# A change to a kernel

A Trainium2 kernel in raw Bass. Each change is traced through the code before it is run; then its result is given, and at the end why.

## The inputs

The reference program's inputs, by name, type and shape:

~~~text
x: float32 [4, 256, 512]
ctx_4096: float32 [4, 1601, 512]
L0_xattn_Wq: float32 [512, 512]
L0_xattn_Wk: float32 [512, 128]
L0_xattn_Wv: float32 [512, 128]
L0_xattn_Wo: float32 [512, 512]
L0_ffn_gate_w: float32 [16, 512]
L0_ffn_u: float32 [896, 512]
L0_ffn_g: float32 [896, 512]
L0_ffn_d: float32 [512, 896]
~~~

## The kernel

This version passes the check below. Parts that the changes do not touch are left out, as marked.

~~~python
from contextlib import ExitStack
import concourse.bass as bass
from concourse import mybir
F32 = mybir.dt.float32
F32R = mybir.dt.float32r
U32 = mybir.dt.uint32
ACT = mybir.ActivationFunctionType
ALU = mybir.AluOpType
AX = mybir.AxisListType
P = 128
B, S, D = 4, 256, 512
SK = 1601
C = D // P
HEADS, KV, HD = 32, 8, 16
REP = HEADS // KV
# ... lines 16 to 24 left out
FOUR = 4
E, INTER = 16, 56
F = E * INTER
FC = F // P
EPS = 1e-5
CONSTS = 9
PARTS = ((0, 0), (0, 1), (1, 0))
ZROW, MROW = 64, 96
SROWS = MROW + 2
KB = 1024
AT_IDENT, AT_EPS, AT_NUMBERS = 0, KB // 2, KB // 2 + 64
AT_ATT = KB
AT_WO = 33 * KB
# ... lines 38 to 43 stand in the diff
AT_GATE = 181 * KB
AT_WO_PARTS = 185 * KB
AT_GATE_RAW = 201 * KB
AT_EXPAND = 204 * KB
# ... lines 48 to 52 left out
def k_base(nc):
    return (nc.sbuf_base + 63) // 64 * 64
def product(pe, out, lhsT, rhs, chunks, first=True, last=True, between=None):
    steps = [(p, q, c) for p, q in PARTS for c in chunks]
    for i, (p, q, c) in enumerate(steps):
        mm = pe.matmul(out, lhsT(p, c), rhs(q, c), start=first and i == 0,
                       stop=last and i == len(steps) - 1)
        if between and (i + 1) % len(chunks) == 0:
# ... lines 61 to 67 stand in the diff
            size *= n
        t = nc.alloc_sbuf_tensor_at(name, shape, dt, offset=base[0])
        base[0] += (size + 63) // 64 * 64
        return t
# ... lines 72 to 81 stand in the diff
    mean_var = sb("mean_var", [P, 8, 2], F32)
# ... lines 83 to 89 stand in the diff
    w_loaded = [sem(f"w_loaded{i}") for i in range(3)]
    w_ready = sem("w_ready")
    w_hi_done = sem("w_hi_done")
    id_zero = sem("id_zero")
    id_ready = sem("id_ready")
    tok_loaded = [sem(f"tok_loaded{i}") for i in range(2)]
# ... lines 96 to 101 left out
    turned = sem("turned")
    turn_hi = sem("turn_hi")
    turn_lo = sem("turn_lo")
    kq_ready = sem("kq_ready")
    kq_hi = sem("kq_hi")
    kq_lo = sem("kq_lo")
# ... lines 108 to 111 left out
    v_free = sem("v_free")
    consts = sem("consts")
# ... lines 114 to 116 left out
    def tiles(r):
        return 4 if r < 3 else 1
    def rows(r):
# ... lines 120 to 125 stand in the diff
        for u in range(2):
            sp.dma_start(tok[u][:], x_tok[512 * u:512 * u + 512, :].rearrange("(t p) d -> p t d", p=P)
                         ).then_inc(tok_loaded[u], 16)
# ... lines 129 to 132 left out
        def load(b, r):
            if isinstance(b, int) and b == 0 and r < 2:
                sp.wait_ge(turned, 4 * (r + 1))
            elif r < 2:
                sp.wait_ge(turned, first_tile(b - 1, r + 2) + tiles(r + 2))
            else:
                sp.wait_ge(turned, first_tile(b, r - 2) + 4)
            src = k.ctx[bass.ds(b, 1), 512 * r:512 * r + P * (tiles(r) - 1) + rows(r), :]
            sp.dma_start(tok[r % 2][0:rows(r), 0:tiles(r), :],
                         src.rearrange("o (t p) d -> p (o t) d", p=rows(r))).then_inc(tok_loaded[r % 2], 16)
        def store_k(b, r):
            sp.wait_ge(kq_lo, QU + 4 * b + r + 1)
            n = P * (tiles(r) - 1) + rows(r)
# ... lines 146 to 148 left out
        def store_q(u):
            for m in range(C):
                sp.wait_ge(kq_lo, 4 * u + m + 1)
# ... lines 152 to 155 left out
        load(0, 0)
        load(0, 1)
        store_q(0)
        load(0, 2)
        store_q(1)
        load(0, 3)
        store_k(0, 0)
        def batch(b):
            for r in range(4):
                load(b, r)
                if r < 3:
                    store_k(b - 1, r + 1)
            store_k(b, 0)
        with sp.Fori(1, B - 1) as b:
# ... lines 170 to 177 stand in the diff
        for r in range(1, 4):
            store_k(B - 1, r)
    def gpsimd(pool):
        nc.gpsimd.memset(k.ident[:], 0.0).then_inc(id_zero, 1)
        pool.wait_ge(id_zero, 1)
        nc.gpsimd.affine_select(out=k.ident[:], in_=k.ident[:], compare_op=ALU.not_equal, fill=1.0, base=0,
                                pattern=[[-1, P]], channel_multiplier=1).then_inc(id_ready, 1)
        for i, (lo, hi) in enumerate(((0, D), (D, D + P), (D + P, D + 2 * P))):
            pool.wait_ge(w_loaded[i], 16)
            nc.gpsimd.tensor_copy(w[0][:, :, lo:hi], wraw[:, :, lo:hi]).then_inc(w_hi_done, 1)
            pool.wait_ge(w_hi_done, i + 1)
# ... lines 189 to 195 stand in the diff
        for i in range(2):
            nc.gpsimd.memset(band[i][:], 0.5).then_inc(consts, 1)
        pool.wait_ge(consts, 4)
        for i in range(2):
            nc.gpsimd.affine_select(out=band[i][:], in_=band[i][:], compare_op=ALU.is_ge, fill=0.0,
                                    base=INTER * E * i, pattern=[[1, F]], channel_multiplier=-INTER
                                    ).then_inc(consts, 1)
            pool.wait_ge(consts, 5 + 2 * i)
            nc.gpsimd.affine_select(out=band[i][:], in_=band[i][:], compare_op=ALU.is_ge, fill=0.0,
                                    base=INTER - 1 - INTER * E * i, pattern=[[-1, F]], channel_multiplier=INTER
                                    ).then_inc(consts, 1)
            pool.wait_ge(consts, 6 + 2 * i)
        nc.gpsimd.tensor_tensor(k.expand[0:2 * E, :], band[0][:], band[1][:], ALU.add).then_inc(consts, 1)
    def tensor(pe):
        early = iter(range(UNITS))
        def row():
# ... lines 212 to 223 stand in the diff
                for c in range(C):
                    mm = pe.transpose(turn_bank[bank_no(r, j)][:, P * c:P * c + np_],
                                      tok[r % 2][0:np_, j, P * c:P * (c + 1)], k.ident[0:np_, 0:np_])
                mm.then_inc(turned, 1)
                if between and j % 2 == 1:
                    between()
        def turn_x(u):
            for j in range(4):
                t = 4 * u + j
                pe.wait_ge(ln_done, t + 1)
                if t >= 3:
                    pe.wait_ge(turn_lo, t - 2)
                for c in range(C):
                    mm = pe.transpose(turn_bank[t % 3][:, P * c:P * (c + 1)], tok[u][:, j, P * c:P * (c + 1)], k.ident[:])
                mm.then_inc(turned, 1)
        def q_of(u):
            pe.wait_ge(turn_lo, 4 * (u + 1))
            pe.wait_ge(w_ready, 1)
            for m in range(C):
                n = 4 * u + m
                if n >= 2:
# ... lines 245 to 256 stand in the diff
            pe.wait_ge(vt_copied, 4 * b + r + 1)
            pe.wait_ge(v_free, 4 * b + r + 1)
            for j in range(n):
                mm = pe.transpose(v_bank[0:np_, P * j:P * (j + 1)], vT[:, P * j:P * j + np_], k.ident[:])
            mm.then_inc(v_ready, 1)
        pe.wait_ge(id_ready, 1)
# ... lines 263 to 279 stand in the diff
        act.sem_inc(v_free, 1)
        def turn_part(slot, j, t, np_, bank):
            act.wait_ge(turned, t + 1)
            src = turn_bank[bank].rearrange("p (c n) -> p c n", c=C)[:, :, 0:np_]
            nc.scalar.activation(tokT[slot][0][:, :, P * j:P * j + np_], src, ACT.Copy).then_inc(turn_hi, 1)
# ... lines 285 to 296 stand in the diff
                n = 4 * u + m
                act.wait_ge(kq_ready, n + 1)
# ... lines 299 to 309 stand in the diff
            act.wait_ge(v_ready, 4 * b + r + 1)
            dst = k.v[0:np_, bass.ds(2 * b, 2), 4 * r:4 * r + n, :].rearrange("p h t d -> p t h d")
            src = v_bank[0:np_, 0:P * n].rearrange("p (t h d) -> p t h d", t=n, h=2)
            nc.scalar.activation(dst, src, ACT.Copy).then_inc(v_free, 1)
        act.wait_ge(eps_ready, 1)
        for u in range(2):
            act.wait_ge(var_ready, 4 * (u + 1))
            nc.scalar.activation(std[:, 4 * u:4 * u + 4], mean_var[:, 4 * u:4 * u + 4, 1], ACT.Sqrt,
                                 bias=k.eps[:]).then_inc(std_ready, 1)
# ... lines 319 to 334 stand in the diff
            dve.wait_ge(turn_hi, t + 1)
            src = turn_bank[bank].rearrange("p (c n) -> p c n", c=C)[:, :, 0:np_]
            hi, lo = (tokT[slot][p][:, :, P * j:P * j + np_] for p in range(2))
            nc.vector.tensor_tensor(lo, src, hi.bitcast(F32), ALU.subtract).then_inc(turn_lo, 1)
        early = iter(range(UNITS))
        def row():
# ... lines 341 to 348 stand in the diff
        def kq_part(n, slot, cols):
            dve.wait_ge(kq_hi, n + 1)
            nc.vector.tensor_tensor(out[slot][1][:, 0:cols], kq_bank[slot][:, 0:cols],
                                    out[slot][0][:, 0:cols].bitcast(F32), ALU.subtract).then_inc(kq_lo, 1)
# ... lines 353 to 359 stand in the diff
            dve.wait_ge(tok_loaded[u], 16)
            for j in range(4):
                nc.vector.bn_stats(stats[:, 4 * u + j, :], tok[u][:, j, :]).then_inc(stats_ready, 1)
# ... lines 363 to 368 left out
            for j in range(4):
                nc.vector.tensor_scalar(tok[u][:, j, :], tok[u][:, j, :], mean_var[:, 4 * u + j, 0:1],
                                        rstd[:, 4 * u + j:4 * u + j + 1], ALU.subtract, ALU.mult
                                        ).then_inc(ln_done, 1)
        for u in range(2):
# ... lines 374 to 391 stand in the diff
    k.all_stored, k.all_v, k.all_kq = 32 * (QU // 2 + 2 * B), 4 * B, QU + 4 * B
    return Programs(sync, gpsimd, tensor, scalar, vector)
def attend(nc, k):
    base = [k_base(nc) + AT_WORK]
    def sb(name, shape, dt):
        size = 4
        for n in shape[1:]:
            size *= n
        t = nc.alloc_sbuf_tensor_at(name, shape, dt, offset=base[0])
        base[0] += (size + 63) // 64 * 64
        return t
    def sem(name):
        return k.sem(name)
    ks, qs = [None] * FOUR, [None] * FOUR
    def operands(i):
        ks[i] = sb(f"ks{i}", [P, SK], F32R)
        qs[i] = sb(f"qs{i}", [P, QC], F32R)
    operands(0)
    piece_max = [sb(f"piece_max{i}", [P, UNITS], F32) for i in range(2)]
# ... lines 411 to 418 stand in the diff
    operands(3)
    vg = [sb(f"vg{i}", [P, TILES, 2 * HD], F32) for i in range(2)]
    probs = [sb(f"probs{i}", [P, QC], F32) for i in range(FOUR)]
    pv = [sb(f"pv{i}", [P, S], F32) for i in range(2)]
    sums = sb("sums", [P, FOUR * QC // P], F32)
    inv_sums = sb("inv_sums", [P, FOUR * QC // P], F32)
    inv = sb("inv", [P, 2, S], F32)
    att = sb("att", [P, 2, S], F32)
    tick = sb("tick", [P, 1], F32)
# ... lines 428 to 434 stand in the diff
    fixed_rows = sem("fixed_rows")
    loaded = [sem(f"qk_loaded{i}") for i in range(FOUR)]
    max_loaded = [sem(f"max_loaded{i}") for i in range(FOUR)]
# ... lines 438 to 441 left out
    scores_ready = sem("scores_ready")
# ... lines 443 to 448 left out
    inv_ready = sem("inv_ready")
    inv_stored = sem("inv_stored")
    inv_loaded = sem("inv_loaded")
# ... lines 452 to 458 stand in the diff
    TURNS = GROUPS // FOUR
# ... lines 460 to 465 stand in the diff
    def units(part):
        return range(UNITS * part // TILES, UNITS * (part + 1) // TILES)
    def row_steps(g, i, t, last):
# ... lines 469 to 477 left out
    def index(g, step, last=False):
        if step == "max":
            return (UNITS + 1) * (g + 1) + (2 if not last else -1)
        if isinstance(g, int) and g == 0:
            return step
# ... lines 483 to 489 stand in the diff
            for u in units(part):
                if u == 3:
                    do(0, 0, "max")
                do(1, 1, u)
    W_UNITS = 3 * FC + 1
    def raw_blocks(n):
        m = n % FC
        if n < 2 * FC:
            return [(k.g_raw, k.u_raw)[n // FC][:, m, P * c:P * (c + 1)] for c in range(C)]
        if n < 3 * FC:
            return [d_raw[:, c, P * m:P * (m + 1)] for c in range(C)]
        return [gate_raw[:, P * c:P * (c + 1)] for c in range(C)]
    def turned_home(n):
        m = n % FC
        if n < 2 * FC:
            return (k.gT_full, k.uT_full)[n // FC][:, :, P * m:P * (m + 1)]
        if n < 3 * FC:
            return k.dT_full[:, m, :].rearrange("p (c n) -> p c n", c=C)
        return k.gateT[0][:, :, 0:E]
    def width(n):
        return P if n < 3 * FC else E
    def turned_bank(n):
        return k.bank[:, n % 4, 0:C * width(n)]
    def turn_slots(last):
        return [divmod(s, TILES) for s in range(1, FOUR * TILES + (0 if last else 1))]
    def stage1_done(engine):
        engine.wait_ge(k.v_done, k.all_v)
        engine.wait_ge(k.v_free, k.all_v + 1)
        engine.wait_ge(k.kq_lo, k.all_kq)
        for i in range(2):
            engine.wait_ge(k.stored[i], k.all_stored)
    def fix_rows(pool, i):
        nc.gpsimd.memset(ks[i][ZROW:MROW, :].bitcast(F32), 0.0).then_inc(fixed_rows, 1)
        nc.gpsimd.memset(ks[i][MROW:SROWS, :].bitcast(F32), 1.0).then_inc(fixed_rows, 1)
        nc.gpsimd.memset(qs[i][ZROW:MROW, :].bitcast(F32), 0.0).then_inc(fixed_rows, 1)
        pool.wait_ge(fixed_rows, 3 * (i + 1))
# ... lines 526 to 532 stand in the diff
        for p in range(2):
            nc.gpsimd.memset(k.gateT[p][:, :, E:].bitcast(F32), 0.0).then_inc(fixed_rows, 1)
        def copy(h, i):
            for rows, t0, t1 in ((P, 0, TILES - 1), (LAST, TILES - 1, TILES)):
                src = k.v[0:rows, bass.ds(h + i // FOUR, 1), t0:t1, HD * (i % FOUR):HD * (i % FOUR + 1)]
                nc.gpsimd.tensor_copy(vg[i % 2][0:rows, t0:t1, 0:HD],
                                      src.rearrange("p o t d -> p (o t) d")).then_inc(v_ready, 1)
        def after():
            nc.gpsimd.tensor_tensor(tick[:], k.eps[:], k.eps[:], ALU.add)
        def divide(h):
# ... lines 543 to 550 left out
            after()
            nc.gpsimd.tensor_tensor(here[1], att[:], here[0].bitcast(F32), ALU.subtract).then_inc(att_lo, 1)
        pool.sem_inc(att_ready, 1)
        pool.sem_inc(att_lo, 1)
# ... lines 555 to 561 stand in the diff
                                ).then_inc(wo_lo, 1)
        def copy_next(h, i):
            pool.wait_ge(pv_done, TILES * (FOUR * h + i + 1))
            copy(h, i + 2)
# ... lines 566 to 576 left out
    def load(sp, h, i):
        g = FOUR * h + i
        for part in range(2):
            sp.dma_start(ks[i][2 * HD * part:2 * HD * (part + 1), :].bitcast(F32),
                         k.k_dram[part, bass.ds(HD * g, HD), :].partition_broadcast(2)
                         ).then_inc(loaded[i], 16)
            src = k.q_dram[part, bass.ds(REP * HD * g, REP * HD), :].rearrange("(h d) q -> d h q", h=REP)
            for row in (HD * part, HD * (part + 2)):
                sp.dma_start(qs[i][row:row + HD, :].bitcast(F32).rearrange("d (h q) -> d h q", h=REP),
                             src).then_inc(loaded[i], 16)
    def sync(sp):
        def put_max(g, i, last=False):
            sp.wait_ge(rows_free, index(g, "max", last) + 1 + 3)
            for n, src in enumerate((max_hi, max_lo)):
                row = MROW + n
                sp.dma_start(qs[i % FOUR][row:row + 1, :].bitcast(F32).rearrange("o (j q) -> o j q", j=NQ),
                             src[i % 2][:].bitcast(F32)).then_inc(max_loaded[i % FOUR], 16)
        def put_pv(h, i):
            sp.wait_ge(pv_free, FOUR * h + i + 2)
            for j in range(REP):
                row = 64 * (i % 2) + HD * j
                sp.dma_start(k.att[1][row:row + HD, bass.ds(2 * h + i // 2, 1), :].bitcast(F32)
# ... lines 599 to 609 left out
        def replicate(h):
            sp.wait_ge(inv_ready, h + 2)
            sp.wait_ge(att_ready, h + 1)
            sp.dma_start(k.inv_dram.rearrange("(a n) (b q) -> (a n b) q", a=2, b=8), inv_sums[:]
                         ).then_inc(inv_stored, 16)
            sp.wait_ge(inv_stored, 16 * (h + 1))
            for c in range(2):
# ... lines 617 to 623 stand in the diff
        load(sp, 0, 3)
        sp.dma_start(k.wo_raw[:], k.wo.rearrange("(c p) n -> p c n", p=P)).then_inc(wo_loaded, 16)
        put_max(0, 0)
        def group(h, i, first):
            put_max(FOUR * h + i + 1, i + 1)
            sp.wait_ge(scores_ready, TILES * (FOUR * h + i + 1))
            load(sp, h + 1, i)
# ... lines 631 to 650 left out
        replicate(TURNS - 1)
        sp.wait_ge(inv_loaded, 32 * TURNS)
    def rows_step_pe(pe, g, i, step, last=False):
# ... lines 654 to 668 stand in the diff
        pe.matmul(bank[:, 0:PIECE], qs[i % FOUR][0:MROW, P * j:P * (j + 1)],
                  ks[i % FOUR][0:MROW, STARTS[piece]:STARTS[piece] + PIECE],
                  start=True, stop=True).then_inc(rows_ready, 1)
    def tensor(pe):
        def rows_step(g, i, step, last=False):
            rows_step_pe(pe, g, i, step, last)
# ... lines 675 to 694 left out
        def slot(h, i, t, last):
            scores(h, i, t)
            for g, ii, step in row_steps(FOUR * h + i, i, t, last):
                rows_step(g, ii, step, last and ii == FOUR - 1)
            p_v(h, *divmod(TILES * i + t - 1, TILES))
        def turn_weights(n):
            for at, loaded_sem, count in ((0, k.gu_loaded, 32), (2 * FC, d_loaded, 16), (3 * FC, gate_loaded, 16)):
# ... lines 702 to 708 stand in the diff
            mm.then_inc(turned, 1)
        weights = iter(range(W_UNITS))
        def row_and_weights(g, i, step):
            n = next(weights, None)
# ... lines 713 to 726 stand in the diff
        with pe.Fori(0, TURNS - 1) as h:
            for i, t in turn_slots(False):
                slot(h, i, t, False)
        for i, t in turn_slots(True):
            slot(TURNS - 1, i, t, True)
        p_v(TURNS - 1, FOUR - 1, TILES - 1)
    def scalar(act):
        act.sem_inc(pv_free, 1)
# ... lines 735 to 744 stand in the diff
            nc.scalar.activation(probs[s % FOUR][0:keys(t), :], score_bank[s % 2][0:keys(t), :], ACT.Exp,
                                 scale=HD ** -0.5).then_inc(probs_ready, 1)
        def take_pv(h, i):
# ... lines 748 to 765 left out
    def rows_step_dve(dve, g, i, step, last=False):
        bank, n = bank_of(g, step), index(g, step, last)
        dve.wait_ge(rows_ready, n + 1)
        if step == "max":
            nc.vector.tensor_copy(max_hi[i % 2][:], bank[0:NQ, 0:P]).then_inc(max_split, 1)
            dve.wait_ge(max_split, g + 1)
            nc.vector.tensor_tensor(max_lo[i % 2][:], bank[0:NQ, 0:P], max_hi[i % 2][:].bitcast(F32),
                                    ALU.subtract).then_inc(rows_free, 1)
            return
        nc.vector.tensor_reduce(piece_max[i % 2][:, step:step + 1], bank[:, 0:PIECE], AX.X, ALU.max
                                ).then_inc(rows_free, 1)
        if step == UNITS - 1:
            dve.wait_ge(rows_free, n + 1 + 3)
            nc.vector.tensor_reduce(neg_max[i % 2][:], piece_max[i % 2][:].rearrange("p (j c) -> p j c", c=PIECES),
                                    AX.X, ALU.max, negate=True).then_inc(max_ready, 1)
# ... lines 781 to 793 stand in the diff
            for i, t in turn_slots(False):
                for g, ii, step in row_steps(FOUR * h + i, i, t, False):
                    rows_step(g, ii, step)
                if (i, t) == (0, 8):
                    invert(dve, h)
        for i, t in turn_slots(True):
            for g, ii, step in row_steps(FOUR * (TURNS - 1) + i, i, t, True):
                rows_step(g, ii, step, ii == FOUR - 1)
# ... lines 802 to 805 left out
        for i, (w, parts) in enumerate(((k.gT_full, k.gT), (k.uT_full, k.uT), (k.dT_full, k.dT))):
# ... lines 807 to 810 left out
            nc.vector.tensor_tensor(parts[1][:], w[:], parts[0][:].bitcast(F32), ALU.subtract).then_inc(w_lo, 1)
# ... lines 812 to 814 left out
    k.load, k.fix_rows, k.rows_step_pe, k.rows_step_dve, k.rows_free = load, fix_rows, rows_step_pe, rows_step_dve, rows_free
    k.invert_last = lambda dve: invert(dve, TURNS)
    return Programs(sync, gpsimd, tensor, scalar, vector)
def mix(nc, k):
    def sem(name):
        return k.sem(name)
# ... lines 821 to 823 left out
    def tiny(name, shape, dt=F32, where="small"):
# ... lines 825 to 827 left out
        t = k.at(name, shape, room[where], dt)
# ... lines 829 to 833 left out
    logits, top_logit = tiny("logits", [P, NT, E]), tiny("top_logit", [P, NT, 8])
    exps, total, inv_total = tiny("exps", [P, NT, E]), tiny("total", [P, NT]), tiny("inv_total", [P, NT])
    prob, top, top_at = tiny("prob", [P, NT, E]), tiny("top", [P, NT, 8]), tiny("top_at", [P, NT, 8], U32)
    two, inv_two = tiny("two", [P, NT]), tiny("inv_two", [P, NT])
    share, at_f = tiny("share", [P, NT, 2]), tiny("at_f", [P, NT, 2])
    w1, w2, w = (tiny(f"w_{n}", [P, NT, E], where="more") for n in ("first", "second", "both"))
    wparts = tiny("wparts", [P, NT, 2 * E], where="more")
    assert room["small"] <= AT_TURNED and room["more"] <= AT_EXPAND
    ltT = k.at("ltT", [E, B * S], AT_ATT)
    wo_bank = [k.bank[:, i, :] for i in range(T)]
    turn_bank = [k.bank[:, 2 + i, :] for i in range(2)]
    lt_bank = [k.bank[:, 4 + i, 0:S] for i in range(2)]
    logit_bank = k.bank[:, 3, 0:NT * E]
    wt_bank = k.bank[:, 6:8, :].rearrange("p b n -> p (b n)")
# ... lines 848 to 854 left out
    turned = sem("xn_turned")
    turn_hi, turn_lo = sem("xn_hi"), sem("xn_lo")
# ... lines 857 to 860 left out
    step = sem("router_step")
# ... lines 862 to 867 left out
    def tensor(pe):
        def project_out(t):
# ... lines 870 to 874 left out
            product(pe, wo_bank[t % 2], lambda p, c: k.att[p][:, C * b + c, col:col + P],
                    lambda p, c: k.wo_part[p][:, c, :], range(C)).then_inc(wo_ready, 1)
        def turn(t):
            pe.wait_ge(xn_ready, t + 1)
            if t >= 2:
                pe.wait_ge(turn_lo, t - 1)
            for c in range(C):
                mm = pe.transpose(turn_bank[t % 2][:, P * c:P * (c + 1)], xn[t % 2][:, P * c:P * (c + 1)],
                                  k.ident[:])
            mm.then_inc(turned, 1)
        def logits_of(b):
            pe.wait_ge(turn_lo, T * (b + 1))
# ... lines 887 to 891 left out
            product(pe, lt_bank[b % 2], lambda p, c: k.gateT[p][:, c, :],
                    lambda p, c: k.xnT[p][:, c, S * b:S * (b + 1)], range(C)).then_inc(lt_ready, 1)
# ... lines 894 to 903 left out
        for b in range(B):
            pe.wait_ge(lt_copied, b + 1)
            for t in range(T * b, T * (b + 1)):
                mm = pe.transpose(logit_bank[:, E * t:E * (t + 1)], ltT[:, P * t:P * (t + 1)], k.ident[0:E, 0:E])
# ... lines 908 to 912 left out
        for t in range(NT):
            mm = pe.transpose(wt_bank[0:2 * E, P * t:P * (t + 1)], wparts[:, t, :], k.ident[:])
        mm.then_inc(wt_turned, 1)
    def scalar(act):
# ... lines 917 to 920 left out
        for t in range(NT):
            if t + 1 < NT:
                std_of(t + 1)
            act.wait_ge(turned, t + 1)
            nc.scalar.activation(k.xnT[0][:, :, P * t:P * (t + 1)],
                                 turn_bank[t % 2].rearrange("p (c n) -> p c n", c=C), ACT.Copy
                                 ).then_inc(turn_hi, 1)
            b = t // T - 1
            if b >= 0 and t % T == 0:
                act.wait_ge(lt_ready, b + 1)
                nc.scalar.activation(ltT[:, S * b:S * (b + 1)], lt_bank[b % 2][0:E, :], ACT.Copy
# ... lines 932 to 934 left out
        nc.scalar.activation(ltT[:, S * b:S * (b + 1)], lt_bank[b % 2][0:E, :], ACT.Copy).then_inc(lt_copied, 1)
# ... lines 936 to 941 left out
        nc.scalar.activation(k.wT[0:2 * E, :], wt_bank[0:2 * E, :], ACT.Copy).then_inc(wt_ready, 1)
    def vector(dve):
        dve.wait_ge(k.x_loaded, 16)
        dve.wait_ge(k.consts, CONSTS)
# ... lines 946 to 955 left out
        def normalise(t):
# ... lines 957 to 959 left out
            if t >= 2:
                dve.wait_ge(turned, t - 1)
            V.tensor_scalar(xn[t % 2][:], k.res[:, t, :], mean_var[:, t, 0:1], rstd[:, t:t + 1], ALU.subtract,
                            ALU.mult).then_inc(xn_ready, 1)
        def split(t):
# ... lines 965 to 968 left out
            hi, lo = (k.xnT[p][:, :, P * t:P * (t + 1)] for p in range(2))
            V.tensor_tensor(lo, turn_bank[t % 2].rearrange("p (c n) -> p c n", c=C), hi.bitcast(F32),
                            ALU.subtract).then_inc(turn_lo, 1)
# ... lines 972 to 987 left out
        def over(column):
            return column.broadcast_to([P, NT, E])
# ... lines 990 to 993 left out
        V.tensor_tensor(logits[:], logits[:], over(top_logit[:, :, 0:1]), ALU.subtract).then_inc(less_top, 1)
# ... lines 995 to 1012 left out
        numbers = k.expert_no[:].unsqueeze(1).broadcast_to([P, NT, E])
# ... lines 1014 to 1021 left out
        mark(V.tensor_copy(wparts[:, :, 0:E].bitcast(F32R), w[:]))
        marked()
        V.tensor_tensor(wparts[:, :, E:], w[:], wparts[:, :, 0:E], ALU.subtract).then_inc(w_split, 1)
    k.wt_ready = wt_ready
    return Programs(None, gpsimd, tensor, scalar, vector)
def experts(nc, k):
    def sem(name):
        return k.sem(name)
    T = S // P
    h = [k.at(f"h_{n}", [P, FC, S], AT_ATT + 7 * KB * i, F32R) for i, n in enumerate(("hi", "lo"))]
    work = AT_ATT + 14 * KB
    BANK = (0, 1, 0, 1, 0, 1, 2)
    tanh = [k.at(f"tanh{i}", [P, S], work + KB * i) for i in range(3)]
    gated = k.at("gated", [P, S], work + 3 * KB)
    gated_up = k.at("gated_up", [P, S], work + 4 * KB)
    full = [k.at(f"h_full{i}", [P, S], work + KB * (5 + i)) for i in range(3)]
    gu_bank = [k.bank[:, i, :] for i in range(3)]
    share_bank = [k.bank[:, 3 + i, 0:S] for i in range(3)]
    down_bank = [k.bank[:, 6 + t, :] for t in range(T)]
# ... lines 1041 to 1051 left out
    def turn_slots():
        return [divmod(s, FC) for s in range(2, FC + 2)]
# ... lines 1054 to 1060 left out
    def gate_up(pe, b, m):
        for i, w in enumerate((k.gT, k.uT)):
            product(pe, gu_bank[BANK[m]][:, S * i:S * (i + 1)], lambda p, c: w[p][:, c, P * m:P * (m + 1)],
                    lambda p, c: k.xnT[p][:, c, bass.ds(S * b, S)], range(C))
    def tensor(pe):
        def first(b, m):
            n = FC * b + m
            if not isinstance(n, int) or n >= 2:
# ... lines 1069 to 1072 left out
        def second(b, m):
            pe.wait_ge(h_ready, FC * b + m + 1)
            if m == 0:
                pe.wait_ge(down_free, b + 1)
            for t in range(T):
                mm = product(pe, down_bank[t], lambda p, c: h[p][:, c, P * t:P * (t + 1)],
                             lambda p, c: k.dT[p][:, c, :], [m], first=m == 0, last=m == FC - 1)
            if m == FC - 1:
                mm.then_inc(down_ready, 1)
        pe.wait_ge(k.wt_ready, 1)
        pe.wait_ge(k.consts, CONSTS)
        first(0, 0)
        first(0, 1)
        with pe.Fori(0, B - 1) as b:
            for i, m in turn_slots():
                first(b + i, m)
                second(b, FC * i + m - 2)
        for i, m in turn_slots():
            if i == 0:
                first(B - 1, m)
            second(B - 1, FC * i + m - 2)
    def scalar(act):
        def gate(b, m):
            act.wait_ge(gu_ready, FC * b + m + 1)
            nc.scalar.activation(tanh[BANK[m]][:], gu_bank[BANK[m]][:, 0:S], ACT.Tanh, scale=0.5
                                 ).then_inc(tanh_ready, 1)
        def hi_part(b, m):
            act.wait_ge(full_ready, FC * b + m + 1)
# ... lines 1101 to 1104 left out
        with act.Fori(0, B - 1) as b:
            for i, m in turn_slots():
                gate(b + i, m)
                hi_part(b + (FC * i + m - 1) // FC, (m - 1) % FC)
        for m in range(2, FC):
            gate(B - 1, m)
            hi_part(B - 1, m - 1)
        hi_part(B - 1, FC - 1)
    def vector(dve):
        dve.sem_inc(down_free, 1)
        V = nc.vector
        def gate(b, m):
            n, i = FC * b + m, BANK[m]
# ... lines 1118 to 1124 left out
        def lo_part(b, m):
            dve.wait_ge(h_hi, FC * b + m + 1)
            V.tensor_tensor(h[1][:, m, :], full[BANK[m]][:], h[0][:, m, :].bitcast(F32), ALU.subtract
# ... lines 1128 to 1138 left out
        with dve.Fori(0, B - 1) as b:
            for i, m in turn_slots():
                gate(b + i, m)
                lo_part(b + (FC * i + m - 1) // FC, (m - 1) % FC)
            output(b)
        for m in range(2, FC):
            gate(B - 1, m)
            lo_part(B - 1, m - 1)
        lo_part(B - 1, FC - 1)
# ... lines 1148 to 1150 left out
def build(nc, x, ctx_4096, wq, wk, wv, wo, gate_w, u, g, d, y):
    with ExitStack() as ctx:
        k = Plan()
        k.x, k.ctx, k.wq, k.wk, k.wv, k.wo, k.gate_w, k.u, k.g, k.d, k.y = x, ctx_4096, wq, wk, wv, wo, gate_w, u, g, d, y
        psum = ctx.enter_context(nc.psum_tensor("psum", [P, 8, 512], F32))
        k.bank = psum
        fixed = k_base(nc)
        def at(name, shape, offset, dt=F32):
            return nc.alloc_sbuf_tensor_at(name, shape, dt, offset=fixed + offset)
        k.at = at
        k.ident = at("ident", [P, P], AT_IDENT)
        k.eps = at("eps", [P, 1], AT_EPS)
        k.expert_no = at("expert_no", [P, E], AT_NUMBERS)
        k.g_raw, k.u_raw = (at(f"{n}_raw", [P, FC, D], AT_ATT + 14 * KB * i) for i, n in enumerate(("g", "u")))
        k.att = [at(f"att_{n}", [P, B * C, S], AT_ATT + 16 * KB * i, F32R) for i, n in enumerate(("hi", "lo"))]
        k.wo_raw = at("wo_raw", [P, C, D], AT_WO)
        k.wo_part = [at(f"wo_{n}", [P, C, D], AT_WO_PARTS + 8 * KB * i, F32R) for i, n in enumerate(("hi", "lo"))]
        shapes = [P, C, F], [P, C, F], [P, FC, D]
        k.gT_full, k.uT_full, k.dT_full = (at(f"{n}T_full", shape, AT_TURNED + 14 * KB * i)
                                           for i, (n, shape) in enumerate(zip("gud", shapes)))
        k.gT, k.uT, k.dT = ([at(f"{n}T_{p}", shape, start + 14 * KB * i, F32R)
                             for p, start in (("hi", AT_V), ("lo", AT_TURNED))]
                            for i, (n, shape) in enumerate(zip("gud", shapes)))
        k.gateT = [at(f"gateT_{n}", [P, C, P], AT_GATE + 2 * KB * i, F32R) for i, n in enumerate(("hi", "lo"))]
        k.expand = at("expand", [P, F], AT_EXPAND, F32R)
        k.res = at("res", [P, B * S // P, D], AT_RES)
        k.xnT = [at(f"xnT_{n}", [P, C, B * S], AT_XN + 16 * KB * i, F32R) for i, n in enumerate(("hi", "lo"))]
        k.wT = at("wT", [P, B * S], AT_WT, F32R)
        k.v = at("v", [P, 2 * B, TILES, REP * HD], AT_V)
        k.k_dram = nc.dram_tensor("k_parts", [2, GROUPS * HD, SK], F32, kind="Internal").ap()
        k.q_dram = nc.dram_tensor("q_parts", [2, B * D, S], F32, kind="Internal").ap()
        k.sums_dram, k.inv_dram = (nc.dram_tensor(n, [FOUR * REP, S], F32, kind="Internal").ap()
                                   for n in ("sums", "inv_sums_dram"))
        k.sem = lambda name: ctx.enter_context(nc.semaphore(name))
# ... lines 1185 to 1189 left out
        def _(sp):
# ... lines 1191 to 1194 left out
        def _(pool):
# ... lines 1196 to 1199 left out
        def _(pe):
# ... lines 1201 to 1203 left out
        def _(act):
# ... lines 1205 to 1207 left out
        def _(dve):
# ... lines 1209 to 1213 left out
def kernel(**inputs):
# ... lines 1215 to 1224 left out
    for i, (shape, dtype) in enumerate(_OUTS):
# ... lines 1226 to 1231 left out
~~~

## The check

Each version is built for the chip and then run in the instruction-level simulator with its race detector on. The run must end, and the outputs must be finite and agree with the reference within bounds. A version can fail by a data race, a semaphore race, a deadlock, NaN or inf, wrong values, a read of memory that it has not written, or a refusal by the build. The simulator fills memory that was never written with NaN and refuses most reads of bytes that still belong to an earlier tile.

## Change 1, to the kernel above

~~~diff
--- before.py
+++ after.py
@@ -38,6 +38,7 @@
 AT_TURNED = 41 * KB
 AT_V = 83 * KB
 AT_WORK = 109 * KB
+AT_EARLY_END = AT_WORK + 23 * KB
 AT_RES = AT_WORK + 17 * KB
 AT_XN = AT_RES + 16 * KB
 AT_WT = AT_XN + 32 * KB
@@ -61,7 +62,7 @@
             between()
     return mm
 def project(nc, k):
-    base = [k_base(nc) + AT_WORK]
+    base = [k_base(nc) + AT_EARLY_END]
     def sb(name, shape, dt):
         size = 4
         for n in shape[1:]:
@@ -72,10 +73,10 @@
     def sem(name):
         return k.sem(name)
     wraw = sb("wraw", [P, C, D + 2 * P], F32)
-    base[0] += KB
     w = [sb(f"w{n}", [P, C, D + 2 * P], F32R) for n in ("hi", "lo")]
     tok = [sb(f"tok{i}", [P, 4, D], F32) for i in range(2)]
-    tokT = [[sb(f"tokT{n}{i}", [P, C, 4 * P], F32R) for n in ("hi", "lo")] for i in range(2)]
+    tokT = [[k.at(f"tokT{n}{i}", [P, C, 4 * P], AT_TURNED + 8 * KB * (2 * i + j), F32R)
+             for j, n in enumerate(("hi", "lo"))] for i in range(2)]
     out = [[sb(f"out{n}{i}", [P, 4 * P], F32R) for n in ("hi", "lo")] for i in range(2)]
     vT = k.at("vT", [P, 4 * P], AT_WO - 2 * KB)
     stats = sb("stats", [P, 8, 6], F32)
@@ -83,7 +84,7 @@
     std = sb("std", [P, 8], F32)
     rstd = sb("rstd", [P, 8], F32)
     assert base[0] - k_base(nc) <= AT_EXPAND
-    band = [k.at(f"band{i}", [2 * E, F], AT_TURNED + 4 * KB * i) for i in range(2)]
+    band = [k.at(f"band{i}", [2 * E, F], AT_TURNED + 32 * KB + 4 * KB * i) for i in range(2)]
     turn_bank = [k.bank[:, i, :] for i in range(3)]
     kq_bank = [k.bank[:, 4 + i, :] for i in range(2)]
     vt_bank, v_bank = k.bank[:, 6, :], k.bank[:, 7, :]
@@ -120,6 +121,9 @@
         return P if r < 3 else LAST
     def bank_no(r, j):
         return (4 * r + j) % 3
+    FIRST_TILES, LAST_TILE = range(3), range(3, 4)
+    def following(b, r):
+        return b + (r + 1) // 4, (r + 1) % 4
     def first_tile(b, r):
         return X_TILES + TILES * b + 4 * r
     def sync(sp):
@@ -170,8 +174,8 @@
             batch(b)
         for i in range(2):
             sp.wait_ge(stored[i], 32 * (QU // 2 + 2))
-        sp.wait_ge(w_ready, 3)
-        k.load(sp, 0, 0)
+        for i in range(2):
+            k.load(sp, 0, i)
         batch(B - 1)
         for raw, w_dram in ((k.g_raw, k.g), (k.u_raw, k.u)):
             sp.dma_start(raw[:], w_dram.rearrange("(m p) d -> p m d", p=P)).then_inc(k.gu_loaded, 16)
@@ -189,7 +193,8 @@
             nc.gpsimd.tensor_tensor(w[1][:, :, lo:hi], wraw[:, :, lo:hi], w[0][:, :, lo:hi].bitcast(F32),
                                     ALU.subtract).then_inc(w_ready, 1)
         pool.wait_ge(w_ready, 3)
-        k.fix_rows(pool, 0)
+        for i in range(2):
+            k.fix_rows(pool, i)
         nc.gpsimd.memset(k.expand[:].bitcast(F32), 0.0).then_inc(consts, 1)
         nc.gpsimd.iota(k.expert_no[:], [[1, E]], base=0, channel_multiplier=0,
                        allow_small_or_imprecise_dtypes=True).then_inc(consts, 1)
@@ -212,12 +217,13 @@
             step = next(early, None)
             if step is not None:
                 k.rows_step_pe(pe, 0, 0, step)
-        def turn_ctx(b, r, between=None):
-            pe.wait_ge(tok_loaded[r % 2], 16 * (2 + 2 * b + r // 2))
-            if r == 0:
-                pe.wait_ge(turn_lo, first_tile(b, 0))
+        def turn_ctx(b, r, some, between=None):
+            if some[0] == 0:
+                pe.wait_ge(tok_loaded[r % 2], 16 * (2 + 2 * b + r // 2))
+                if r == 0:
+                    pe.wait_ge(turn_lo, first_tile(b, 0))
             np_ = rows(r)
-            for j in range(tiles(r)):
+            for j in some[:tiles(r)]:
                 t = first_tile(b, r) + j
                 if j > 0 or r > 0:
                     pe.wait_ge(turn_lo, t - 2)
@@ -245,12 +251,16 @@
                     pe.wait_ge(kq_lo, n - 1)
                 product(pe, kq_bank[n % 2], lambda p, c: w[p][:, c, P * m:P * (m + 1)],
                         lambda p, c: tokT[u][p][:, c, :], range(C)).then_inc(kq_ready, 1)
-        def kv_of(b, r, between=None):
+        def unit(b, r, then, between=None):
+            if then:
+                turn_ctx(*then, FIRST_TILES, between)
             n, np_ = tiles(r), rows(r)
             pe.wait_ge(turn_lo, first_tile(b, r) + n)
             cols = P * (n - 1) + np_ + np_ % 2
             product(pe, vt_bank[:, 0:cols], lambda p, c: w[p][:, c, D + P:D + 2 * P],
                     lambda p, c: tokT[r % 2][p][:, c, 0:cols], range(C), between=between).then_inc(vt_ready, 1)
+            if then and then[1] < 3:
+                turn_ctx(*then, LAST_TILE, between)
             pe.wait_ge(kq_lo, QU + 4 * b + r - 1)
             product(pe, kq_bank[r % 2][:, 0:cols], lambda p, c: w[p][:, c, D:D + P],
                     lambda p, c: tokT[r % 2][p][:, c, 0:cols], range(C), between=between).then_inc(kq_ready, 1)
@@ -263,17 +273,14 @@
         turn_x(0)
         turn_x(1)
         q_of(0)
-        turn_ctx(0, 0)
+        turn_ctx(0, 0, range(4))
         q_of(1)
         pe.wait_ge(w_ready, 3)
         with pe.Fori(0, B - 1) as b:
             for r in range(4):
-                turn_ctx(b + (r + 1) // 4, (r + 1) % 4)
-                kv_of(b, r)
+                unit(b, r, following(b, r))
         for r in range(4):
-            if r < 3:
-                turn_ctx(B - 1, r + 1, row)
-            kv_of(B - 1, r, row)
+            unit(B - 1, r, following(B - 1, r) if r < 3 else None, row)
         for _ in range(UNITS):
             row()
     def scalar(act):
@@ -285,12 +292,12 @@
         def turn_x(u):
             for j in range(4):
                 turn_part(u, j, 4 * u + j, P, (4 * u + j) % 3)
-        def turn_ctx(b, r):
+        def turn_ctx(b, r, some):
             if isinstance(b, int) and b == 0 and r == 0:
                 act.wait_ge(kq_ready, 4)
-            else:
+            elif some[0] == 0:
                 act.wait_ge(kq_ready, QU + 4 * b + r - 1)
-            for j in range(tiles(r)):
+            for j in some[:tiles(r)]:
                 turn_part(r % 2, j, first_tile(b, r) + j, rows(r), bank_no(r, j))
         def q_of(u):
             for m in range(C):
@@ -299,11 +306,15 @@
                 if n >= 2:
                     act.wait_ge(stored[n % 2], 32 * (n // 2))
                 nc.scalar.activation(out[n % 2][0][:], kq_bank[n % 2], ACT.Copy).then_inc(kq_hi, 1)
-        def kv_of(b, r):
+        def unit(b, r, then):
+            if then:
+                turn_ctx(*then, FIRST_TILES)
             n, np_ = tiles(r), rows(r)
             cols = P * (n - 1) + np_
             act.wait_ge(vt_ready, 4 * b + r + 1)
             nc.scalar.activation(vT[:, 0:cols], vt_bank[:, 0:cols], ACT.Copy).then_inc(vt_copied, 1)
+            if then and then[1] < 3:
+                turn_ctx(*then, LAST_TILE)
             act.wait_ge(kq_ready, QU + 4 * b + r + 1)
             act.wait_ge(stored[r % 2], 32 * (QU // 2 + 2 * b + r // 2))
             nc.scalar.activation(out[r % 2][0][:, 0:cols], kq_bank[r % 2][:, 0:cols], ACT.Copy).then_inc(kq_hi, 1)
@@ -319,16 +330,13 @@
         turn_x(0)
         turn_x(1)
         q_of(0)
-        turn_ctx(0, 0)
+        turn_ctx(0, 0, range(4))
         q_of(1)
         with act.Fori(0, B - 1) as b:
             for r in range(4):
-                turn_ctx(b + (r + 1) // 4, (r + 1) % 4)
-                kv_of(b, r)
+                unit(b, r, following(b, r))
         for r in range(4):
-            if r < 3:
-                turn_ctx(B - 1, r + 1)
-            kv_of(B - 1, r)
+            unit(B - 1, r, following(B - 1, r) if r < 3 else None)
     def vector(dve):
         dve.sem_inc(k.rows_free, 3)
         def turn_part(slot, j, t, np_, bank):
@@ -341,8 +349,8 @@
             step = next(early, None)
             if step is not None:
                 k.rows_step_dve(dve, 0, 0, step)
-        def turn_ctx(b, r, between=None):
-            for j in range(tiles(r)):
+        def turn_ctx(b, r, some, between=None):
+            for j in some[:tiles(r)]:
                 turn_part(r % 2, j, first_tile(b, r) + j, rows(r), bank_no(r, j))
                 if between and j % 2 == 1:
                     between()
@@ -353,7 +361,13 @@
         def q_of(u):
             for m in range(C):
                 kq_part(4 * u + m, m % 2, 4 * P)
-        def kv_of(b, r):
+        def unit(b, r, then, between=None):
+            for some in (FIRST_TILES, LAST_TILE):
+                if then and (some[0] == 0 or then[1] < 3):
+                    turn_ctx(*then, some, between)
+                if between:
+                    for _ in PARTS:
+                        between()
             kq_part(QU + 4 * b + r, r % 2, P * (tiles(r) - 1) + rows(r))
         nc.vector.memset(k.eps[:], EPS).then_inc(eps_ready, 1)
         for u in range(2):
@@ -374,18 +388,13 @@
             for j in range(4):
                 turn_part(u, j, 4 * u + j, P, (4 * u + j) % 3)
         q_of(0)
-        turn_ctx(0, 0)
+        turn_ctx(0, 0, range(4))
         q_of(1)
         with dve.Fori(0, B - 1) as b:
             for r in range(4):
-                turn_ctx(b + (r + 1) // 4, (r + 1) % 4)
-                kv_of(b, r)
+                unit(b, r, following(b, r))
         for r in range(4):
-            if r < 3:
-                turn_ctx(B - 1, r + 1, row)
-            for _ in range(2 * len(PARTS)):
-                row()
-            kv_of(B - 1, r)
+            unit(B - 1, r, following(B - 1, r) if r < 3 else None, row)
         for _ in range(UNITS):
             row()
     k.consts, k.stored, k.v_free, k.kq_lo, k.v_done = consts, stored, v_free, kq_lo, v_ready
@@ -411,8 +420,8 @@
     neg_max = [sb(f"neg_max{i}", [P, NQ], F32) for i in range(2)]
     max_hi = [sb(f"max_hi{i}", [NQ, P], F32R) for i in range(2)]
     max_lo = [sb(f"max_lo{i}", [NQ, P], F32R) for i in range(2)]
-    assert base[0] - k_base(nc) <= AT_WORK + 13 * KB
     operands(1)
+    assert base[0] - k_base(nc) <= AT_EARLY_END
     assert base[0] - k_base(nc) >= AT_RES
     operands(2)
     assert base[0] - k_base(nc) >= AT_XN
@@ -428,7 +437,7 @@
     assert base[0] - k_base(nc) <= AT_GATE
     d_raw = k.at("d_raw", [P, C, F], AT_WO_PARTS)
     gate_raw = k.at("gate_raw", [E, D], AT_GATE_RAW)
-    early_bank = k.bank[:, 3, :]
+    early_bank = [k.bank[:, i, :] for i in (3, 0, 1, 2)]
     score_bank = [k.bank[:, 2 * i:2 * i + 2, :].rearrange("p b n -> p (b n)") for i in range(2)]
     pv_bank = k.bank[:, 4, 0:S]
     row_bank = [k.bank[:, 5 + i, :] for i in range(3)]
@@ -452,7 +461,7 @@
     att_ready, att_hi, att_lo = sem("att_ready"), sem("att_hi"), sem("att_lo")
     d_loaded, gate_loaded, wo_loaded = sem("d_loaded"), sem("gate_loaded"), sem("wo_loaded")
     turned = sem("w_turned")
-    copied = sem("w_copied")
+    copied = [sem(f"w_copied{i}") for i in range(2)]
     gate_lo = sem("gate_lo")
     wo_hi, wo_lo = sem("wo_hi"), sem("wo_lo")
     w_hi, w_lo = sem("w_hi"), sem("w_lo")
@@ -460,6 +469,7 @@
     MOVES = 16 * (REP + 1)
     FIXED = 3 * FOUR + 4
     AHEAD = TILES + 6
+    ONE_BANK = 22
     PER_TURN = FOUR * (UNITS + 1)
     def keys(t):
         return P if t < TILES - 1 else LAST
@@ -483,7 +493,7 @@
         return (UNITS + 1) * g - 1 + step + (step >= 3)
     def bank_of(g, step):
         if isinstance(g, int) and g == 0 and step != "max":
-            return early_bank
+            return early_bank[0 if step < ONE_BANK else 1 + (step - ONE_BANK) % 3]
         return row_bank[index(0 if step == "max" or (isinstance(g, int) and g == 0) else 3, step) % 3]
     def first_rows(do):
         for part in range(AHEAD - TILES):
@@ -526,7 +536,7 @@
     def gpsimd(pool):
         stage1_done(pool)
         pool.wait_ge(k.consts, CONSTS)
-        for i in range(1, FOUR):
+        for i in range(2, FOUR):
             fix_rows(pool, i)
         for i in range(2):
             nc.gpsimd.memset(vg[i][:, :, HD:], 1.0).then_inc(fixed_rows, 1)
@@ -555,7 +565,8 @@
         copy(0, 0)
         copy(0, 1)
         pool.wait_ge(wo_loaded, 16)
-        pool.wait_ge(copied, 3 * FC)
+        for i in range(2):
+            pool.wait_ge(copied[i], (3 * FC + 1 - i) // 2)
         nc.gpsimd.tensor_copy(k.wo_part[0][:], k.wo_raw[:]).then_inc(wo_hi, 1)
         pool.wait_ge(wo_hi, 1)
         nc.gpsimd.tensor_tensor(k.wo_part[1][:], k.wo_raw[:], k.wo_part[0][:].bitcast(F32), ALU.subtract
@@ -617,7 +628,6 @@
                 src = k.inv_dram[8 * c:8 * (c + 1), :].unsqueeze(1).broadcast_to([8, HD, S])
                 sp.dma_start(inv[:, c, :], src).then_inc(inv_loaded, 16)
         stage1_done(sp)
-        load(sp, 0, 1)
         sp.dma_start(d_raw[:], k.d.rearrange("(c p) f -> p c f", p=P)).then_inc(d_loaded, 16)
         sp.dma_start(gate_raw[:], k.gate_w).then_inc(gate_loaded, 16)
         load(sp, 0, 2)
@@ -654,15 +664,15 @@
         bank = bank_of(g, step)
         if step == "max":
             pe.wait_ge(max_ready, g + 1)
-        if bank is early_bank:
+        if isinstance(g, int) and g == 0 and step != "max" and step < ONE_BANK:
             pe.wait_ge(rows_free, step + 3)
         else:
             pe.wait_ge(rows_free, index(g, step, last) + 1)
         if step == "max":
             pe.transpose(bank[0:NQ, 0:P], neg_max[i % 2][:], k.ident[:]).then_inc(rows_ready, 1)
             return
-        if bank is early_bank and step == 0:
-            pe.wait_ge(fixed_rows, 3)
+        if isinstance(g, int) and g < 2 and step == 0:
+            pe.wait_ge(fixed_rows, 3 * (g + 1))
         if step == 0:
             pe.wait_ge(loaded[i % FOUR], 24 * (g - i % FOUR) + 96)
         j, piece = divmod(step, PIECES)
@@ -702,7 +712,7 @@
                 if n == at:
                     pe.wait_ge(loaded_sem, count)
             if n >= 4:
-                pe.wait_ge(copied, n - 3)
+                pe.wait_ge(copied[n % 2], n // 2 - 1)
             w = width(n)
             for c, blk in enumerate(raw_blocks(n)):
                 mm = pe.transpose(turned_bank(n)[:, w * c:w * (c + 1)], blk, k.ident[0:w, 0:w])
@@ -713,14 +723,15 @@
             if n is not None:
                 turn_weights(n)
             rows_step(g, i, step)
-        stage1_done(pe)
+        pe.wait_ge(k.kq_lo, k.all_kq)
+        pe.wait_ge(k.v_free, k.all_v + 1)
         pe.wait_ge(rows_free, UNITS + 3)
-        pe.wait_ge(fixed_rows, FIXED)
         first_rows(row_and_weights)
         for n in weights:
             turn_weights(n)
-        pe.wait_ge(copied, W_UNITS)
-        pe.wait_ge(gate_lo, 1)
+        pe.wait_ge(fixed_rows, FIXED)
+        for i in range(2):
+            pe.wait_ge(copied[i], (W_UNITS + 1 - i) // 2)
         scores(0, 0, 0)
         for g, ii, step in row_steps(0, 0, 0, False):
             rows_step(g, ii, step)
@@ -735,10 +746,10 @@
         for i in range(2):
             act.sem_inc(pv_moved[i], MOVES)
         act.wait_ge(k.consts, CONSTS)
-        for n in range(W_UNITS):
+        for n in range(0, W_UNITS, 2):
             act.wait_ge(turned, n + 1)
             nc.scalar.activation(turned_home(n), turned_bank(n).rearrange("p (c n) -> p c n", c=C), ACT.Copy
-                                 ).then_inc(copied, 1)
+                                 ).then_inc(copied[0], 1)
         def exponential(h, i, t):
             s = TILES * i + t
             act.wait_ge(scores_ready, TILES * FOUR * h + s + 1)
@@ -781,13 +792,29 @@
     def vector(dve):
         def rows_step(g, i, step, last=False):
             rows_step_dve(dve, g, i, step, last)
-        first_rows(rows_step)
+        weights = iter(range(W_UNITS))
+        def copy_weights(n):
+            src = turned_bank(n).rearrange("p (c n) -> p c n", c=C)
+            if n % 2:
+                dve.wait_ge(turned, n + 1)
+                nc.vector.tensor_copy(turned_home(n), src).then_inc(copied[1], 1)
+        def row_and_weights(g, i, step):
+            n = next(weights, None)
+            if n is not None:
+                copy_weights(n)
+            rows_step(g, i, step)
+        dve.wait_ge(k.v_done, k.all_v)
+        dve.wait_ge(k.consts, CONSTS)
+        first_rows(row_and_weights)
+        for n in weights:
+            copy_weights(n)
+        n = W_UNITS - 1
+        assert n % 2
+        dve.wait_ge(copied[1], W_UNITS // 2)
+        nc.vector.tensor_tensor(k.gateT[1][:, :, 0:E], turned_bank(n).rearrange("p (c n) -> p c n", c=C),
+                                k.gateT[0][:, :, 0:E].bitcast(F32), ALU.subtract).then_inc(gate_lo, 1)
         stage1_done(dve)
         nc.vector.memset(sums[:], 1.0).then_inc(sums_loaded, 16)
-        n = W_UNITS - 1
-        dve.wait_ge(copied, W_UNITS)
-        nc.vector.tensor_tensor(k.gateT[1][:, :, 0:E], turned_bank(n).rearrange("p (c n) -> p c n", c=C),
-                                k.gateT[0][:, :, 0:E].bitcast(F32), ALU.subtract).then_inc(gate_lo, 1)
         for g, ii, step in row_steps(0, 0, 0, False):
             rows_step(g, ii, step)
         with dve.Fori(0, TURNS - 1) as h:
~~~

### Trace

1. Hunks in order.
- `AT_EARLY_END` = AT_WORK + 23 KB; `project` now allocates from there. The KB gap goes; `tokT` moves to AT_TURNED and `band` to AT_TURNED + 32 KB.
- `following`, `FIRST_TILES` and `LAST_TILE` are new. Sync loads groups 0 and 1 early without the `w_ready` wait; Pool fixes rows 0 and 1 early.
- PE, ACT and DVE: `kv_of` becomes `unit`, with the next turn split 3 + 1 tiles around the vt product.
- `attend`: the assert moves; early banks are 3, 0, 1, 2; `copied` becomes two semaphores; `ONE_BANK` = 22.
- Pool's fix loop starts at 2 and its `copied` wait is split; `load(sp, 0, 1)` leaves sync.
- PE: row waits change, the stage waits narrow, and `fixed_rows` moves. The closing `copied` wait is split, and `pe.wait_ge(gate_lo, 1)` is gone.
- ACT copies even weight units; DVE copies odd ones, then makes `gateT[1]`.

2. Space. `ks` is 6404 bytes, padded to 6464; `qs` is 4096; one pair is 10560. With 32 units, `piece_max` takes 256, `neg_max` 128, and `max_hi`/`max_lo` 2048. The sum is 2 * 10560 + 2432 = 23552 = 23 * 1024, so the `<=` assert holds exactly. `project` needs 3 * 12288 + 16384 + 8192 + 384 = 61824 from 135168, ending at 196992, below AT_EXPAND at 208896. `tokT` fills 41 to 73 KB; `band` ends near 80.5 KB, below AT_V at 83 KB. Space closes.

3. Do the early loads of group 1 meet live bytes? `ks1`/`qs1` end at 132 KB, where `wraw` begins. `load` fills rows 0 to 63 and `fix_rows` rows 64 up, so they are disjoint. The DRAM sources belong to batch 0 and stand behind the same `stored` waits as group 0. The dropped `w_ready` wait protected no overlap that remains.

4. Does the split turn deadlock? PE in `unit(B-1, 0)`: tiles 0 to 2 with one row after j = 1, the vt product with three rows, tile 3 with one row, the kq product with three. That is 8. DVE does turns with one row, three rows, tile 3 with one row, three rows, also 8. ACT takes tile 3 after `vt_ready`, whose product needs only the three rows DVE serves first. Unit 1 gives 8 again (16), unit 2 gives 6 (`tiles(3)` is 1, so j = 0 and no row), reaching 22; unit 3 gives 6, reaching 28. The orders match.

5. Does splitting expose `tokT` or `tok`? ACT's first part for slot r waits `kq_ready` >= QU + 4b + r - 1, covering the slot's previous reader, and the last tile follows on the same queue. `tok_loaded` is likewise waited on before the first part. For j > 0, `turn_lo` >= t - 2 frees the bank three tiles back. Closed.

6. Do early rows collide with turn banks 0 to 2? Step 22 first occurs in unit 3's product, after PE waited `turn_lo` for every tile. Step 25 reuses bank 0 with `rows_free` >= 26; less the initial 3, steps 0 to 22 are done. In `attend`, `rows_free` >= UNITS + 3 precedes the first weight turn. These banks are clean.

7. Weight units: `W_UNITS` = 3 * 7 + 1 = 22. PE at n = 4 waits `copied[0]` >= 1 (unit 0), at n = 5 `copied[1]` >= 1 (unit 1), at n = 21 `copied[1]` >= 9 (unit 17, same bank 1). Each frees the right bank. `first_rows` makes 32 * 6 // 13 = 14 row steps plus one max, so 15 units interleave and 15 to 21 follow on both engines. Pool's waits, 11 and 10, cover units 0 to 20 before `wo_part` overwrites `d_raw`. `fixed_rows` reaches 3 * 4 + 4 = 16, equal to FIXED.

8. Are the homes free? `gT_full` lies over `tokT`, but PE turns weights only after all `kq_lo`; `band` is covered by the `consts` waits on ACT and DVE. `gateT` lies over `tok1`, already transposed. Closed.

9. Who still reads bank 1 when the weight phase ends? `turned_bank(21)` is bank 21 % 4 = 1. DVE issues `nc.vector.tensor_copy(turned_home(n), src).then_inc(copied[1], 1)` for n = 21, the eleventh increment. It waits `copied[1]` >= 11, then issues the subtraction, which again reads `turned_bank(n)`, bank 1, and increments `gate_lo`.

10. What holds PE? It waits `fixed_rows` 16, `copied[0]` >= (22 + 1) // 2 = 11 and `copied[1]` >= 22 // 2 = 11. The last is met by the copy, before the subtraction reads. PE then runs `scores(0, 0, 0)`, whose target `score_bank[0]` is `k.bank[:, 0:2, :]`, banks 0 and 1. The old version had `pe.wait_ge(gate_lo, 1)` between; nothing printed replaces it.

11. Could another chain order the two? The 15 early rows lie before DVE's unit 15. DVE's next `rows_free` increment follows the subtraction, but those row steps come after `scores(0, 0, 0)` on PE. `put_max(0, 0)` needs the early max row only. `fixed_rows` is Pool's, and ACT's even copies do not depend on the subtraction. The body of `scores` (lines 675 to 694) is left out; its operand loads and group 0's maximum do not come from after the subtraction. The Trainium skill's PSUM page says a TensorE write and a VectorE read on one bank and quadrant need a semaphore between them; hardware does not arbitrate and reports a collision. Issue order on two queues gives no order here.

12. Forecast: counts, space and the split turns hold. The unordered pair is DVE's `gateT[1]` read of bank 1 against PE's first score write there. It exists on every run for a race detector and precedes any value damage in `gateT[1]`. The likely failure is a data race in PSUM; the only doubt is a hidden wait in `scores`.

Verdict before the run: it fails with a data race (chance of passing: 7 in 100).

### Result

The version failed with a data race.

~~~text
PsumBankConflict: PSUM bank conflict (core 0): PE WRITE(psum) and the earlier DVE READ(psum) both use PSUM bank 1, partitions 0-31, and nothing orders them: the earlier instruction is DVE instruction #172 and engine PE is only synchronized with DVE instructions through #171.
Prior Instruction I-5408 : DVE TensorTensor wait:S[w_copied1]>=11 out=[dt.float32r@gateT_lo_69_set:[[512, 128], [128, 4], [1, 16]]] in=[dt.float32@psum_set+512:[[4096, 128], [1, 64]], dt.float32@gateT_hi_68_set:[[512, 128], [128, 4], [1, 16]]] op=AluOpType.subtract  update:S[gate_lo]++1
Current Instruction I-1898 :  PE Matmult out=[dt.float32@psum_set+512:[[4096, 128], [1, 512]]] in=[dt.float32r@qs0_97_set+512:[[1024, 98], [1, 512]], dt.float32r@ks0_96_set:[[1601, 98], [1, 128]]] start_tensor_calc=True stop_tensor_calc=True tile_size=(128, 128) tile_position=(0, 0)  update:S[scores_ready]++1
~~~

## Trying a fix

Steps 9 to 11 found this fault: DVE #172, the `gate_lo` subtraction I-5408, reads bank 1, while I-1898 of `scores` writes it with DVE known only through #171. The repair must supply PE's wait for that read; the removed `gate_lo` wait names exactly it.

~~~diff
--- before.py
+++ after.py
@@ -733,4 +733,5 @@
         for i in range(2):
             pe.wait_ge(copied[i], (W_UNITS + 1 - i) // 2)
+        pe.wait_ge(gate_lo, 1)
         scores(0, 0, 0)
         for g, ii, step in row_steps(0, 0, 0, False):
~~~

`gate_lo` rises when the subtraction completes, so every bank 1 write of `scores` then follows its read. DVE needs only the early rows and unit 21 before it, all issued earlier by PE, so no cycle arises. The overlap of `gateT[1]` with `out` is ordered through `gate_loaded`, whose load follows the `stored` waits. No count or space total changes. Likely to pass; the remaining doubt is a second fault in left-out lines that the first one hid. Chance of passing: 88 in 100.

The patched version passed the check.

The run confirms that the restored wait orders the pair; the patched version was not run on a chip. The patch cures the fault and gives up only the overlap of the subtraction with `scores(0, 0, 0)` and with what PE runs after it. The forecast's "DVE needs only the early rows and unit 21 before it" is false: DVE also waits for `k.v_done`, for `k.consts`, which Pool raises, and for the earlier odd units.

## Why change 1 failed

The rule comes from the Trainium skill's PSUM page: a TensorE write and a VectorE read of one bank and quadrant need a semaphore between them. In the passing kernel `pe.wait_ge(gate_lo, 1)` stood after the `copied` wait and protected the last read of the bank.

A chip could be harmed too. The page says that the hardware neither arbitrates nor stalls: overlapping accesses raise `PSUM_COLLISION`, and colliding reads mostly return wrong data. The subtraction could also read scores instead of gate weights. Whether the two overlap in time on a chip is not run.

The trace in hindsight. Steps 9 and 10 decided it. Step 11 left a hidden wait in the omitted `scores` body open; the message, with DVE known only through #171, settles that none covers the pair.

Step 8 is false where it says "`gateT` lies over `tok1`, already transposed". `gateT[1]` spans bytes 187392 to 189440 and `tok1` ends at 188416, so its last 1024 bytes lie over `out[0][0]`, which store DMAs read. That overlap is ordered: PE turns unit 21 only after `gate_loaded`, and sync starts that load after `stage1_done(sp)`. The patched version keeps that order and passes.

To carry over. When a change splits or moves a copy-out of a PSUM bank and drops a wait, list every reader of that bank and check that the next TensorE write to the same quadrants is ordered after each of them has completed. The order may come from a wait for the reader's own increment or from any chain of waits that follows its completion. The count of an earlier read on the same engine gives no such order.
